# A change to a kernel

A Trainium2 kernel in raw Bass. Each change is traced through the code before it is run; then its result is given, and at the end why.

## The inputs

The reference program's inputs, by name, type and shape:

~~~text
r_dense_features: float32 [2048, 128]
ids: int32 [2048, 26]
tbl_0: float32 [1000, 128]
tbl_1: float32 [1000, 128]
tbl_2: float32 [1000, 128]
tbl_3: float32 [1000, 128]
tbl_4: float32 [1250, 128]
tbl_5: float32 [1250, 128]
tbl_6: float32 [125000, 128]
tbl_7: float32 [1000, 128]
tbl_8: float32 [1000, 128]
tbl_9: float32 [1000, 128]
tbl_10: float32 [1250, 128]
tbl_11: float32 [12500, 128]
tbl_12: float32 [1000, 128]
tbl_13: float32 [1000, 128]
tbl_14: float32 [1250, 128]
tbl_15: float32 [12500, 128]
tbl_16: float32 [1250, 128]
tbl_17: float32 [1000, 128]
tbl_18: float32 [1250, 128]
tbl_19: float32 [1000, 128]
tbl_20: float32 [1250, 128]
tbl_21: float32 [12500, 128]
tbl_22: float32 [1250, 128]
tbl_23: float32 [1000, 128]
tbl_24: float32 [1000, 128]
tbl_25: float32 [12500, 128]
W_top1: float32 [607, 512]
b_top1: float32 [512]
W_top2: float32 [512, 256]
b_top2: float32 [256]
W_top3: float32 [256, 1]
~~~

## The kernel

This version passes the check below.

~~~python
import concourse.bass as bass
from concourse import mybir
from contextlib import ExitStack
P = 128
D = 128
BATCH = 2048
TILES = BATCH // P
TURNS = TILES // 2
SPAN = 2 * P
TABLES = 26
SLOTS = TABLES + 1
LOOKUP_TABLES = [0, 1, 2, 3, 7, 8, 9]
LOOKUPS = len(LOOKUP_TABLES)
LOOKUP_ROWS = 1000
BLOCK = 125
BLOCKS = LOOKUP_ROWS // BLOCK
COUPLES = -(-LOOKUPS // 2)
HOTS = 4
HOT_WAIT = [LOOKUPS - max(u for u in range(LOOKUPS) if u % HOTS == t) for t in range(HOTS)]
HOT_WAIT = [w + t for t, w in enumerate(HOT_WAIT)] + [HOTS] * (LOOKUPS - HOTS)
GATHER_TABLES = [t for t in range(TABLES) if t not in LOOKUP_TABLES]
GATHERS = len(GATHER_TABLES)
ROW_SLOTS = 1 + GATHERS
PACK = 4
PACKS = -(-ROW_SLOTS // PACK)
QUADS = 4
GROUPS = P // QUADS
HALF = GROUPS // 2
GRAM_COLS = SLOTS - 1
COLS = 7
TERMS = COLS + 1
HIDDEN1, HIDDEN2 = 512, 256
CHUNKS1, CHUNKS2 = HIDDEN1 // P, HIDDEN2 // P
STEPS = CHUNKS1 + CHUNKS2 + 1
WIDTH = BLOCKS * D
IN_VECT = SPAN * SLOTS // WIDTH
W_PLACES = 3
ITEMS = LOOKUPS + TERMS
assert LOOKUPS - IN_VECT == 1 and WIDTH == 2 * HIDDEN1
T_PACKS = [[2, 3], [2, 3, 4]]
BANK_ORDER = ([("lookup", t) for t in range(HOTS)] + [("pack", 0, k) for k in T_PACKS[0]]
              + [("lookup", t) for t in range(HOTS, LOOKUPS)] + [("pack", 1, k) for k in T_PACKS[1]])
assert len(BANK_ORDER) % 2 == 0 and COUPLES % 2 == 0
def build(nc, dense, ids, lookup_ids, gather_tables, lookup_tables, w_terms, b1, w2, b2, w3, out):
    fp32, f32r, i32 = mybir.dt.float32, mybir.dt.float32r, mybir.dt.int32
    ACT = mybir.ActivationFunctionType
    ALU = mybir.AluOpType
    with ExitStack() as ctx:
        def sbuf(name, shape, dtype=fp32):
            return ctx.enter_context(nc.sbuf_tensor(name, shape, dtype))
        def psum(name, shape):
            return ctx.enter_context(nc.psum_tensor(name, shape, fp32))
        def sem(name):
            return ctx.enter_context(nc.semaphore(name))
        idx = [sbuf(f"idx{b}", [P, TABLES], i32) for b in range(2)]
        rows = [sbuf(f"rows{b}", [P, ROW_SLOTS, D]) for b in range(2)]
        vecT = sbuf("vecT", [P, SPAN, SLOTS])
        terms_high = sbuf("terms_high", [P, TERMS, SPAN], f32r)
        terms_low = sbuf("terms_low", [P, TERMS, SPAN], f32r)
        h2 = sbuf("h2", [P, CHUNKS2, SPAN])
        y = sbuf("y", [1, SPAN])
        w1_high = sbuf("w1_high", [P, TERMS, HIDDEN1], f32r)
        w1_low = sbuf("w1_low", [P, TERMS, HIDDEN1], f32r)
        w_dense = sbuf("w_dense", [P, HIDDEN1])
        w2s = sbuf("w2s", [P, CHUNKS1, HIDDEN2])
        w3s = sbuf("w3s", [P, CHUNKS2])
        b1s = sbuf("b1s", [P, CHUNKS1])
        b2s = sbuf("b2s", [P, CHUNKS2])
        ident = sbuf("ident", [P, P])
        table_high = [sbuf(f"table_high{t}", [BLOCK, BLOCKS, D], f32r) for t in range(LOOKUPS)]
        table_low = [sbuf(f"table_low{t}", [BLOCK, BLOCKS, D], f32r) for t in range(LOOKUPS)]
        onehot = [sbuf(f"onehot{n}", [BLOCK, BLOCKS, SPAN], f32r) for n in range(HOTS)]
        row_number = sbuf("row_number", [P, BLOCKS])
        lids = sbuf("lids", [LOOKUPS, SPAN], i32)
        lidf = sbuf("lidf", [LOOKUPS, SPAN], f32r)
        pick = sbuf("pick", [LOOKUPS, LOOKUPS, P], f32r)
        terms = sbuf("terms", [P, TERMS, P])
        h1 = sbuf("h1", [P, CHUNKS1, SPAN])
        psT = [psum(f"psT{n}", [P, 512]) for n in range(2)]
        psI = [psum(f"psI{n}", [P, 512]) for n in range(2)]
        psG = [psum(f"psG{n}", [P, 512]) for n in range(2)]
        psM = [psum(f"psM{n}", [P, 512]) for n in range(2)]
        idx_in = [sem(f"idx_in{b}") for b in range(2)]
        dense_in = [sem(f"dense_in{b}") for b in range(2)]
        gathered = [sem(f"gathered{b}") for b in range(2)]
        gathering = sem("gathering")
        constants_in = sem("constants_in")
        lids_in = sem("lids_in")
        lids_taken = sem("lids_taken")
        item_in = [sem(f"item_in{n}") for n in range(ITEMS)]
        ident_zeroed = sem("ident_zeroed")
        ident_ready = sem("ident_ready")
        row_number_ready = sem("row_number_ready")
        pick_ready = sem("pick_ready")
        w_dense_ready = sem("w_dense_ready")
        item_high = sem("item_high")
        item_low = sem("item_low")
        terms_zeroed = sem("terms_zeroed")
        ids_spread = sem("ids_spread")
        onehot_ready = sem("onehot_ready")
        looked_up = sem("looked_up")
        lookup_moved = sem("lookup_moved")
        pack_ready = sem("pack_ready")
        packs_moved = [sem("even_packs_moved"), sem("odd_packs_moved")]
        gram_ready = sem("gram_ready")
        gram_moved = sem("gram_moved")
        terms_high_ready = sem("terms_high_ready")
        terms_low_ready = sem("terms_low_ready")
        mlp_ready = sem("mlp_ready")
        mlp_moved = sem("mlp_moved")
        y_stored = sem("y_stored")
        block = ctx.enter_context(nc.Block())
        def bank(*use):
            if use in BANK_ORDER:
                return psT[BANK_ORDER.index(use) % 2]
            return psG[use[2] % 2]
        def pack_slots(k):
            return min(PACK, ROW_SLOTS - k * PACK)
        def item(n):
            flat = "p j n -> p (j n)"
            if n < LOOKUPS:
                if n < IN_VECT:
                    raw = vecT[0:BLOCK, :, :].rearrange("p s v -> p (s v)")[:, n * WIDTH:(n + 1) * WIDTH]
                else:
                    raw = h1[0:BLOCK, :, :].rearrange(flat)
                return raw, table_high[n][:, :, :].rearrange(flat), table_low[n][:, :, :].rearrange(flat)
            w = n - LOOKUPS
            return w_dense[:, :] if w == COLS else w_place(w), w1_high[:, w, :], w1_low[:, w, :]
        def w_place(w):
            half = CHUNKS1 // 2
            place = [h1[:, 0:half, :], h1[:, half:CHUNKS1, :], h2[:, :, :]][w % W_PLACES]
            return place.rearrange("p j n -> p (j n)")
        @block.sync
        def _(sp):
            def load_idx(turn, b):
                sp.dma_start(idx[b][:, :], ids[bass.ds(turn * SPAN + b * P, P), :]).then_inc(idx_in[b], 16)
            def load_dense(turn, b):
                sp.dma_start(rows[b][:, 0, :], dense[bass.ds(turn * SPAN + b * P, P), :]).then_inc(dense_in[b], 16)
            def load_lids(turn):
                sp.dma_start(lids[:, :], lookup_ids[:, bass.ds(turn * SPAN, SPAN)]).then_inc(lids_in, 16)
            load_idx(0, 0)
            load_lids(0)
            load_idx(0, 1)
            load_dense(0, 0)
            load_dense(0, 1)
            for n in range(ITEMS):
                if n < LOOKUPS:
                    src = lookup_tables[n].rearrange("(k p) d -> p k d", p=BLOCK)
                    sp.dma_start(item(n)[0].rearrange("p (k d) -> p k d", k=BLOCKS), src).then_inc(item_in[n], 16)
                else:
                    w = n - LOOKUPS
                    if w == COLS:
                        sp.dma_start(w_dense[:, :], w_terms[:, w, :]).then_inc(item_in[n], 16)
                        w += 1
                    if w != W_PLACES - 1:
                        sp.wait_ge(item_low, LOOKUPS + max(0, w - W_PLACES + 1))
                    sp.dma_start(w_place(w), w_terms[:, w, :]).then_inc(item_in[n], 16)
                if n == LOOKUPS - 1:
                    sp.wait_ge(lids_taken, 1)
                    load_lids(1)
                    sp.wait_ge(gathered[0], 16 * GATHERS)
                    load_idx(1, 0)
            def loads(turn, more, first=False):
                for b in range(2):
                    if not (b == 0 and first):
                        sp.wait_ge(gathered[b], turn * (16 * GATHERS))
                        load_idx(turn, b)
                    sp.wait_ge(pack_ready, turn * (2 * PACKS) - (1 - b) * PACKS)
                    load_dense(turn, b)
                    if b == 0 and more:
                        sp.wait_ge(lids_taken, turn + 1)
                        load_lids(turn + 1)
            loads(1, True, True)
            with sp.Fori(2, TURNS - 1) as turn:
                loads(turn, True)
            loads(TURNS - 1, False)
        @block.gpsimd
        def _(pool):
            def gather(b):
                for s, t in enumerate(gather_tables):
                    f = GATHER_TABLES[s]
                    pool.indirect_dma_start(
                        out=rows[b][:, 1 + s, :], out_offset=None, in_=t,
                        in_offset=bass.IndirectOffsetOnAxis(ap=idx[b][:, f:f + 1], axis=0),
                    ).then_inc(gathered[b], 16)
            pool.memset(ident[:, :], 0.0).then_inc(ident_zeroed, 1)
            pool.iota(row_number[:, :], pattern=[[BLOCK, BLOCKS]], base=0, channel_multiplier=1,
                      allow_small_or_imprecise_dtypes=True).then_inc(row_number_ready, 1)
            pool.memset(terms[:, :, :], 0.0).then_inc(terms_zeroed, 1)
            pool.wait_ge(ident_zeroed, 1)
            pool.affine_select(out=ident[:, :], in_=ident[:, :], compare_op=ALU.not_equal, fill=1.0,
                               base=0, pattern=[[-1, P]], channel_multiplier=1).then_inc(ident_ready, 1)
            pool.wait_ge(idx_in[0], 16)
            gather(0)
            pool.wait_ge(idx_in[1], 16)
            gather(1)
            with pool.Fori(1, TURNS) as turn:
                for b in range(2):
                    pool.wait_ge(idx_in[b], turn * 16 + 16)
                    pool.wait_ge(pack_ready, turn * (2 * PACKS) - (1 - b) * PACKS)
                    pool.sem_inc(gathering, 1)
                    gather(b)
        @block.tensor
        def _(pe):
            def spread_ids(turn, q, first=False):
                if q >= 2:
                    pe.wait_ge(onehot_ready, turn * LOOKUPS + 2 * (q - 1))
                elif not first:
                    pe.wait_ge(onehot_ready, turn * LOOKUPS - (LOOKUPS - 2 * (COUPLES - 1) if q == 0 else 0))
                for n in range(min(2, LOOKUPS - 2 * q)):
                    last = pe.matmul(psI[q % 2][:, n * SPAN:(n + 1) * SPAN], pick[:, 2 * q + n, :],
                                     lidf[:, :], start=True, stop=True)
                last.then_inc(ids_spread, 1)
            def wait_packs(turn, b, n):
                odd = (n - 1) % 2
                each = PACKS // 2 if odd else -(-PACKS // 2)
                pe.wait_ge(packs_moved[odd], turn * (2 * each) + b * each + (n + 1) // 2)
            def bank_empty(turn, *use, first=False):
                if use not in BANK_ORDER:
                    b, k = use[1:]
                    if k >= PACK:
                        wait_packs(turn, b, k - PACK + 1)
                    elif b == 1 or not first:
                        pe.wait_ge(gram_moved, turn * 4 + 2 * b - 1 + k % 2)
                    return
                at = BANK_ORDER.index(use) - 2
                if at >= 0:
                    before = BANK_ORDER[at]
                    if before[0] == "lookup":
                        pe.wait_ge(lookup_moved, turn * LOOKUPS + before[1] + 1)
                    else:
                        wait_packs(turn, before[1], before[2] + 1)
            def look_up(turn, t, first=False):
                bank_empty(turn, "lookup", t)
                if first:
                    pe.wait_ge(item_low, t + 1)
                pe.wait_ge(onehot_ready, turn * LOOKUPS + t + 1)
                o = bank("lookup", t)[:, 0:SPAN]
                for k in range(BLOCKS):
                    hot = onehot[t % HOTS][:, k, :]
                    pe.matmul(o, table_high[t][:, k, :], hot, start=k == 0, stop=False)
                    last = pe.matmul(o, table_low[t][:, k, :], hot, start=False, stop=k == BLOCKS - 1)
                last.then_inc(looked_up, 1)
            def transpose(turn, b, first=False):
                pe.wait_ge(gathered[b], turn * (16 * GATHERS) + 16 * GATHERS)
                pe.wait_ge(dense_in[b], turn * 16 + 16)
                for k in range(PACKS):
                    bank_empty(turn, "pack", b, k, first=first)
                    for s in range(pack_slots(k)):
                        last = pe.transpose(bank("pack", b, k)[:, s * P:(s + 1) * P],
                                            rows[b][:, k * PACK + s, :], ident[:, :])
                    last.then_inc(pack_ready, 1)
            def gram(turn, b, half):
                if half == 0:
                    wait_packs(turn, b, PACKS - 1)
                    wait_packs(turn, b, PACKS)
                    pe.wait_ge(lookup_moved, turn * LOOKUPS + LOOKUPS)
                for g in range(HALF):
                    for s in range(QUADS):
                        at = b * P + GROUPS * s + HALF * half + g
                        last = pe.matmul(
                            psG[half][32 * s:32 * s + SLOTS, g * GRAM_COLS:(g + 1) * GRAM_COLS],
                            vecT[:, at, :], vecT[:, at, 1:SLOTS], start=True, stop=True)
                last.then_inc(gram_ready, 1)
            def layer1(m, c):
                if c == 0:
                    pe.wait_ge(terms_high_ready, m * 2 + 2)
                if c >= 2:
                    pe.wait_ge(mlp_moved, m * STEPS + c - 1)
                w = slice(c * P, (c + 1) * P)
                o = psM[c % 2][:, 0:SPAN]
                for j in range(TERMS):
                    pe.matmul(o, w1_high[:, j, w], terms_high[:, j, :], start=j == 0, stop=False)
                    pe.matmul(o, w1_low[:, j, w], terms_high[:, j, :], start=False, stop=False)
                if c == 0:
                    pe.wait_ge(terms_low_ready, m * 2 + 2)
                for j in range(TERMS):
                    last = pe.matmul(o, w1_high[:, j, w], terms_low[:, j, :], start=False, stop=j == TERMS - 1)
                last.then_inc(mlp_ready, 1)
            def layer2(m, c):
                pe.wait_ge(mlp_moved, m * STEPS + CHUNKS1)
                for k in range(CHUNKS1):
                    last = pe.matmul(psM[c % 2][:, 0:SPAN], w2s[:, k, c * P:(c + 1) * P], h1[:, k, :],
                                     start=k == 0, stop=k == CHUNKS1 - 1)
                last.then_inc(mlp_ready, 1)
            def layer3(m):
                pe.wait_ge(mlp_moved, m * STEPS + CHUNKS1 + CHUNKS2)
                for k in range(CHUNKS2):
                    last = pe.matmul(psM[0][0:1, 0:SPAN], w3s[:, k:k + 1], h2[:, k, :],
                                     start=k == 0, stop=k == CHUNKS2 - 1)
                last.then_inc(mlp_ready, 1)
            pe.wait_ge(pick_ready, 1)
            pe.wait_ge(lids_taken, 1)
            spread_ids(0, 0, True)
            spread_ids(0, 1, True)
            look_up(0, 0, True)
            look_up(0, 1, True)
            spread_ids(0, 2)
            look_up(0, 2, True)
            look_up(0, 3, True)
            spread_ids(0, 3)
            pe.wait_ge(ident_ready, 1)
            transpose(0, 0, True)
            for t in range(HOTS, LOOKUPS):
                look_up(0, t, True)
            pe.wait_ge(lids_taken, 2)
            spread_ids(1, 0)
            spread_ids(1, 1)
            gram(0, 0, 0)
            gram(0, 0, 1)
            transpose(0, 1)
            spread_ids(1, 2)
            gram(0, 1, 0)
            gram(0, 1, 1)
            spread_ids(1, 3)
            pe.wait_ge(item_low, ITEMS)
            pe.wait_ge(constants_in, 16 * 4)
            def turn_up_to_packs(turn, more):
                for t in range(HOTS):
                    look_up(turn, t)
                transpose(turn, 0)
                look_up(turn, 4)
                layer1(turn - 1, 0)
                look_up(turn, 5)
                if more:
                    pe.wait_ge(lids_taken, turn + 2)
                    spread_ids(turn + 1, 0)
                layer1(turn - 1, 1)
                look_up(turn, 6)
                if more:
                    spread_ids(turn + 1, 1)
                gram(turn, 0, 0)
                layer1(turn - 1, 2)
                gram(turn, 0, 1)
                layer1(turn - 1, 3)
                transpose(turn, 1)
            with pe.Fori(1, TURNS - 1) as turn:
                turn_up_to_packs(turn, True)
                layer2(turn - 1, 0)
                spread_ids(turn + 1, 2)
                gram(turn, 1, 0)
                layer2(turn - 1, 1)
                gram(turn, 1, 1)
                spread_ids(turn + 1, 3)
                layer3(turn - 1)
            last_turn = TURNS - 1
            turn_up_to_packs(last_turn, False)
            gram(last_turn, 1, 0)
            gram(last_turn, 1, 1)
            for m in range(last_turn - 1, last_turn + 1):
                if m == last_turn:
                    pe.wait_ge(mlp_moved, m * STEPS)
                    for c in range(CHUNKS1):
                        layer1(m, c)
                for c in range(CHUNKS2):
                    layer2(m, c)
                layer3(m)
        @block.vector
        def _(dve):
            def pack(turn, b, first=False):
                if not first:
                    dve.wait_ge(gram_moved, turn * 4 - 2 + 2 * b)
                for k in range(0, PACKS, 2):
                    n = pack_slots(k)
                    dve.wait_ge(pack_ready, turn * (2 * PACKS) + b * PACKS + k + 1)
                    dve.tensor_copy(vecT[:, b * P:(b + 1) * P, k * PACK:k * PACK + n],
                                    bank("pack", b, k)[:, 0:n * P].rearrange("d (s p) -> d p s", s=n))\
                       .then_inc(packs_moved[0], 1)
            def make_onehot(turn, t, first=False):
                dve.wait_ge(ids_spread, turn * COUPLES + t // 2 + 1)
                if not first:
                    dve.wait_ge(looked_up, turn * LOOKUPS + t + 1 - HOT_WAIT[t])
                for k in range(BLOCKS):
                    last = dve.tensor_scalar(onehot[t % HOTS][:, k, :],
                                             psI[(t // 2) % 2][0:BLOCK, (t % 2) * SPAN:(t % 2 + 1) * SPAN],
                                             row_number[0:BLOCK, k:k + 1], None, ALU.is_equal)
                last.then_inc(onehot_ready, 1)
            def low_item(n):
                raw, high, low = item(n)
                if n == ITEMS - 1:
                    dve.wait_ge(item_in[n], 2 * 16)
                    dve.tensor_tensor(w_dense[:, :], w_dense[:, :], w_place(COLS + 1), ALU.add)\
                       .then_inc(w_dense_ready, 1)
                dve.wait_ge(item_high, n + 1)
                dve.tensor_tensor(low, raw, high.bitcast(fp32), ALU.subtract).then_inc(item_low, 1)
            def low_terms(tile, b):
                dve.wait_ge(terms_high_ready, tile + 1)
                at = slice(b * P, (b + 1) * P)
                dve.tensor_tensor(terms_low[:, :, at], terms[:, :, :], terms_high[:, :, at].bitcast(fp32),
                                  ALU.subtract).then_inc(terms_low_ready, 1)
            dve.wait_ge(ident_ready, 1)
            dve.tensor_copy(pick[:, :, :],
                            ident[0:LOOKUPS, 0:LOOKUPS].unsqueeze(2).to_broadcast([LOOKUPS, LOOKUPS, P]))\
               .then_inc(pick_ready, 1)
            dve.wait_ge(lids_in, 16)
            dve.tensor_copy(lidf[:, :], lids[:, :]).then_inc(lids_taken, 1)
            dve.wait_ge(row_number_ready, 1)
            for t in range(HOTS - 1):
                make_onehot(0, t, True)
                low_item(t)
            make_onehot(0, HOTS - 1, True)
            for t in range(HOTS - 1, LOOKUPS):
                low_item(t)
            make_onehot(0, 4)
            pack(0, 0, True)
            make_onehot(0, 5)
            for n in range(LOOKUPS, LOOKUPS + 3):
                low_item(n)
            make_onehot(0, 6)
            for n in range(LOOKUPS + 3, LOOKUPS + 6):
                low_item(n)
            make_onehot(1, 0)
            for n in range(LOOKUPS + 6, ITEMS):
                low_item(n)
            make_onehot(1, 1)
            pack(0, 1, True)
            low_terms(0, 0)
            make_onehot(1, 2)
            make_onehot(1, 3)
            def one_turn(turn, more):
                make_onehot(turn, 4)
                make_onehot(turn, 5)
                pack(turn, 0)
                low_terms(turn * 2 - 1, 1)
                make_onehot(turn, 6)
                if more:
                    make_onehot(turn + 1, 0)
                    make_onehot(turn + 1, 1)
                    make_onehot(turn + 1, 2)
                pack(turn, 1)
                low_terms(turn * 2, 0)
            with dve.Fori(1, TURNS - 1) as turn:
                one_turn(turn, True)
                make_onehot(turn + 1, 3)
            one_turn(TURNS - 1, False)
            low_terms(TURNS * 2 - 1, 1)
        @block.scalar
        def _(act):
            def take_lids(turn):
                act.wait_ge(lids_in, turn * 16 + 16)
                act.wait_ge(ids_spread, turn * COUPLES)
                act.activation(lidf[:, :], lids[:, :], ACT.Copy).then_inc(lids_taken, 1)
            def high_item(n):
                raw, high, _ = item(n)
                if n == ITEMS - 1:
                    act.wait_ge(w_dense_ready, 1)
                else:
                    act.wait_ge(item_in[n], 16)
                act.activation(high, raw, ACT.Copy).then_inc(item_high, 1)
            def move_lookup(turn, t):
                act.wait_ge(looked_up, turn * LOOKUPS + t + 1)
                act.activation(vecT[:, :, ROW_SLOTS + t], bank("lookup", t)[:, 0:SPAN], ACT.Copy)\
                   .then_inc(lookup_moved, 1)
            def pack(turn, b):
                for k in range(1, PACKS, 2):
                    n = pack_slots(k)
                    act.wait_ge(pack_ready, turn * (2 * PACKS) + b * PACKS + k + 1)
                    act.activation(vecT[:, b * P:(b + 1) * P, k * PACK:k * PACK + n],
                                   bank("pack", b, k)[:, 0:n * P].rearrange("d (s p) -> d p s", s=n), ACT.Copy)\
                       .then_inc(packs_moved[1], 1)
            def spread(turn, b, half, first=False):
                if half == 0 and not first:
                    act.wait_ge(terms_low_ready, turn * 2 + b)
                act.wait_ge(gram_ready, turn * 4 + 2 * b + half + 1)
                if half == 0:
                    act.activation(terms[:, COLS, :], vecT[:, b * P:(b + 1) * P, 0], ACT.Copy)
                for r in range(QUADS):
                    n = min(COLS, GRAM_COLS - COLS * r)
                    for s in range(QUADS):
                        at = GROUPS * s + HALF * half
                        last = act.activation(
                            terms[32 * r:32 * r + SLOTS, 0:n, at:at + HALF],
                            psG[half][32 * s:32 * s + SLOTS, 0:HALF * GRAM_COLS]
                            .rearrange("f (g v) -> f v g", v=GRAM_COLS)[:, COLS * r:COLS * r + n, :], ACT.Copy)
                last.then_inc(gram_moved, 1)
            def high_terms(turn, b, first=False):
                act.wait_ge(gram_moved, turn * 4 + 2 * b + 2)
                if not first:
                    act.wait_ge(mlp_ready, (turn - 1) * STEPS + CHUNKS1)
                act.activation(terms_high[:, :, b * P:(b + 1) * P], terms[:, :, :], ACT.Copy)\
                   .then_inc(terms_high_ready, 1)
            def relu1(m, c):
                act.wait_ge(mlp_ready, m * STEPS + c + 1)
                act.activation(h1[:, c, :], psM[c % 2][:, 0:SPAN], ACT.Relu, bias=b1s[:, c:c + 1])\
                   .then_inc(mlp_moved, 1)
            def relu2(m, c):
                act.wait_ge(mlp_ready, m * STEPS + CHUNKS1 + c + 1)
                act.activation(h2[:, c, :], psM[c % 2][:, 0:SPAN], ACT.Relu, bias=b2s[:, c:c + 1])\
                   .then_inc(mlp_moved, 1)
            def store_y(m):
                act.wait_ge(mlp_ready, m * STEPS + STEPS)
                act.wait_ge(y_stored, m * 16 + 16)
                act.activation(y[:, :], psM[0][0:1, 0:SPAN], ACT.Copy).then_inc(mlp_moved, 1)
                act.wait_ge(mlp_moved, m * STEPS + STEPS)
                act.dma_start(out[:, bass.ds(m * SPAN, SPAN)], y[:, :]).then_inc(y_stored, 16)
            act.sem_inc(y_stored, 16)
            act.dma_start(w3s[:, :], w3).then_inc(constants_in, 16)
            act.dma_start(b1s[:, :], b1).then_inc(constants_in, 16)
            act.dma_start(b2s[:, :], b2).then_inc(constants_in, 16)
            act.dma_start(w2s[:, :, :], w2.rearrange("(k p) n -> p k n", p=P)).then_inc(constants_in, 16)
            for n in range(LOOKUPS):
                high_item(n)
            act.wait_ge(item_low, IN_VECT)
            for t in range(HOTS):
                move_lookup(0, t)
            take_lids(1)
            pack(0, 0)
            move_lookup(0, 4)
            for n in range(LOOKUPS, LOOKUPS + 3):
                high_item(n)
            move_lookup(0, 5)
            for n in range(LOOKUPS + 3, LOOKUPS + 6):
                high_item(n)
            move_lookup(0, 6)
            act.wait_ge(constants_in, 16 * 4)
            act.wait_ge(terms_zeroed, 1)
            spread(0, 0, 0, True)
            spread(0, 0, 1)
            for n in range(LOOKUPS + 6, ITEMS):
                high_item(n)
            high_terms(0, 0, True)
            pack(0, 1)
            spread(0, 1, 0)
            spread(0, 1, 1)
            high_terms(0, 1, True)
            def turn_up_to_packs(turn, more):
                pack(turn, 0)
                move_lookup(turn, 4)
                if more:
                    take_lids(turn + 1)
                relu1(turn - 1, 0)
                move_lookup(turn, 5)
                relu1(turn - 1, 1)
                move_lookup(turn, 6)
                spread(turn, 0, 0)
                relu1(turn - 1, 2)
                spread(turn, 0, 1)
                relu1(turn - 1, 3)
                high_terms(turn, 0)
                pack(turn, 1)
            for t in range(HOTS):
                move_lookup(1, t)
            with act.Fori(1, TURNS - 1) as turn:
                turn_up_to_packs(turn, True)
                relu2(turn - 1, 0)
                spread(turn, 1, 0)
                relu2(turn - 1, 1)
                spread(turn, 1, 1)
                high_terms(turn, 1)
                move_lookup(turn + 1, 0)
                store_y(turn - 1)
                for t in range(1, HOTS):
                    move_lookup(turn + 1, t)
            last_turn = TURNS - 1
            turn_up_to_packs(last_turn, False)
            spread(last_turn, 1, 0)
            spread(last_turn, 1, 1)
            high_terms(last_turn, 1)
            for m in range(last_turn - 1, last_turn + 1):
                if m == last_turn:
                    for c in range(CHUNKS1):
                        relu1(m, c)
                for c in range(CHUNKS2):
                    relu2(m, c)
                store_y(m)
            act.wait_ge(y_stored, 16 * (TURNS + 1))
def kernel(**inputs):
    import numpy as np
    import concourse.bacc as bacc
    from concourse.bass_utils import run_bass_kernel_spmd
    nc = bacc.Bacc("TRN2", target_bir_lowering=False, num_devices=1)
    arrays = {}
    def give(name, a):
        a = np.ascontiguousarray(a)
        arrays[name] = a
        return nc.dram_tensor(name, a.shape, mybir.dt.from_np(a.dtype), kind="ExternalInput").ap()
    vector_of_slot = [0] + [1 + t for t in GATHER_TABLES + LOOKUP_TABLES]
    w1 = np.asarray(inputs["W_top1"])
    n_pairs = SLOTS * (SLOTS - 1) // 2
    row_of_pair = {}
    for f in range(SLOTS):
        for g in range(f + 1, SLOTS):
            row_of_pair[f, g] = D + len(row_of_pair)
    w_terms = np.zeros((P, COLS + 2, HIDDEN1), w1.dtype)
    for f in range(SLOTS):
        for g in range(f + 1, SLOTS):
            r, j = divmod(g - 1, COLS)
            u, v = sorted((vector_of_slot[f], vector_of_slot[g]))
            w_terms[32 * r + f, j] = w1[row_of_pair[u, v]]
    w_terms[:, COLS] = w1[:D]
    w_terms[:, COLS + 1] = w1[D + n_pairs:]
    ids = np.asarray(inputs["ids"])
    out = nc.dram_tensor("y_out", (1, BATCH), mybir.dt.float32, kind="ExternalOutput").ap()
    build(nc,
          give("dense", inputs["r_dense_features"]), give("ids", ids),
          give("lookup_ids", ids[:, LOOKUP_TABLES].T),
          [give(f"tbl_{t}", inputs[f"tbl_{t}"]) for t in GATHER_TABLES],
          [give(f"tbl_{t}", inputs[f"tbl_{t}"]) for t in LOOKUP_TABLES],
          give("w_terms", w_terms),
          give("b1", np.asarray(inputs["b_top1"]).reshape(CHUNKS1, P).T),
          give("w2", inputs["W_top2"]),
          give("b2", np.asarray(inputs["b_top2"]).reshape(CHUNKS2, P).T),
          give("w3", np.asarray(inputs["W_top3"]).reshape(CHUNKS2, P).T),
          out)
    r = run_bass_kernel_spmd(nc, [arrays], core_ids=[0])
    return r.results[0]["y_out"].reshape(BATCH, 1)
~~~

## The check

Each version is built for the chip and then run in the instruction-level simulator with its race detector on. The run must end, and the outputs must be finite and agree with the reference within bounds. A version can fail by a data race, a semaphore race, a deadlock, NaN or inf, wrong values, a read of memory that it has not written, or a refusal by the build. The simulator fills memory that was never written with NaN and refuses most reads of bytes that still belong to an earlier tile.

## Change 1, to the kernel above

~~~diff
--- before.py
+++ after.py
@@ -9,6 +9,8 @@
 SPAN = 2 * P
 TABLES = 26
 SLOTS = TABLES + 1
+TWICE = 4
+PLACES = SLOTS + TWICE
 LOOKUP_TABLES = [0, 1, 2, 3, 7, 8, 9]
 LOOKUPS = len(LOOKUP_TABLES)
 LOOKUP_ROWS = 1000
@@ -26,17 +28,33 @@
 QUADS = 4
 GROUPS = P // QUADS
 HALF = GROUPS // 2
-GRAM_COLS = SLOTS - 1
-COLS = 7
+ROWS = P // QUADS
+TOP = ROWS // 2
+COLS = 5
 TERMS = COLS + 1
+WHOLE_MOVES = [(2, 0, 0, 1, 5, PLACES), (3, 0, 5, 1, 2, PLACES), (3, 2, 23, 1, 3, PLACES),
+               (0, 0, 13, 1, 5, PLACES), (1, 0, 18, 1, 5, PLACES)]
+TOP_MOVES = [(3, 0, 12, 14, 2, TOP), (2, 0, 7, 1, 5, TOP)]
+LAST_MOVE = (3, 1, 5, 1, 2, 6)
+def pair_places():
+    place = {}
+    for r, to, col, step, count, rows in WHOLE_MOVES + TOP_MOVES + [LAST_MOVE]:
+        for n in range(count):
+            for p in range(rows):
+                place[ROWS * r + p, to + n] = (p % SLOTS, col + n * step)
+    of_pair = {}
+    for at, (f, g) in place.items():
+        if f != g:
+            of_pair[min(f, g), max(f, g)] = at
+    assert len(of_pair) == SLOTS * (SLOTS - 1) // 2
+    return of_pair
 HIDDEN1, HIDDEN2 = 512, 256
 CHUNKS1, CHUNKS2 = HIDDEN1 // P, HIDDEN2 // P
 STEPS = CHUNKS1 + CHUNKS2 + 1
 WIDTH = BLOCKS * D
-IN_VECT = SPAN * SLOTS // WIDTH
-W_PLACES = 3
+W_PLACES = 5
 ITEMS = LOOKUPS + TERMS
-assert LOOKUPS - IN_VECT == 1 and WIDTH == 2 * HIDDEN1
+assert LOOKUPS * WIDTH <= SPAN * PLACES
 T_PACKS = [[2, 3], [2, 3, 4]]
 BANK_ORDER = ([("lookup", t) for t in range(HOTS)] + [("pack", 0, k) for k in T_PACKS[0]]
               + [("lookup", t) for t in range(HOTS, LOOKUPS)] + [("pack", 1, k) for k in T_PACKS[1]])
@@ -54,11 +72,11 @@
             return ctx.enter_context(nc.semaphore(name))
         idx = [sbuf(f"idx{b}", [P, TABLES], i32) for b in range(2)]
         rows = [sbuf(f"rows{b}", [P, ROW_SLOTS, D]) for b in range(2)]
-        vecT = sbuf("vecT", [P, SPAN, SLOTS])
+        vecT = sbuf("vecT", [P, SPAN, PLACES])
         terms_high = sbuf("terms_high", [P, TERMS, SPAN], f32r)
         terms_low = sbuf("terms_low", [P, TERMS, SPAN], f32r)
         h2 = sbuf("h2", [P, CHUNKS2, SPAN])
-        y = sbuf("y", [1, SPAN])
+        y = sbuf("y", [P, 2])
         w1_high = sbuf("w1_high", [P, TERMS, HIDDEN1], f32r)
         w1_low = sbuf("w1_low", [P, TERMS, HIDDEN1], f32r)
         w_dense = sbuf("w_dense", [P, HIDDEN1])
@@ -76,6 +94,7 @@
         pick = sbuf("pick", [LOOKUPS, LOOKUPS, P], f32r)
         terms = sbuf("terms", [P, TERMS, P])
         h1 = sbuf("h1", [P, CHUNKS1, SPAN])
+        w_room = sbuf("w_room", [P, CHUNKS1, SPAN])
         psT = [psum(f"psT{n}", [P, 512]) for n in range(2)]
         psI = [psum(f"psI{n}", [P, 512]) for n in range(2)]
         psG = [psum(f"psG{n}", [P, 512]) for n in range(2)]
@@ -95,7 +114,8 @@
         w_dense_ready = sem("w_dense_ready")
         item_high = sem("item_high")
         item_low = sem("item_low")
-        terms_zeroed = sem("terms_zeroed")
+        whole_moved = sem("whole_moved")
+        tops_moved = sem("tops_moved")
         ids_spread = sem("ids_spread")
         onehot_ready = sem("onehot_ready")
         looked_up = sem("looked_up")
@@ -119,16 +139,14 @@
         def item(n):
             flat = "p j n -> p (j n)"
             if n < LOOKUPS:
-                if n < IN_VECT:
-                    raw = vecT[0:BLOCK, :, :].rearrange("p s v -> p (s v)")[:, n * WIDTH:(n + 1) * WIDTH]
-                else:
-                    raw = h1[0:BLOCK, :, :].rearrange(flat)
+                raw = vecT[0:BLOCK, :, :].rearrange("p s v -> p (s v)")[:, n * WIDTH:(n + 1) * WIDTH]
                 return raw, table_high[n][:, :, :].rearrange(flat), table_low[n][:, :, :].rearrange(flat)
             w = n - LOOKUPS
             return w_dense[:, :] if w == COLS else w_place(w), w1_high[:, w, :], w1_low[:, w, :]
         def w_place(w):
             half = CHUNKS1 // 2
-            place = [h1[:, 0:half, :], h1[:, half:CHUNKS1, :], h2[:, :, :]][w % W_PLACES]
+            place = [h1[:, 0:half, :], h1[:, half:CHUNKS1, :], h2[:, :, :], w_room[:, 0:half, :],
+                     w_room[:, half:CHUNKS1, :]][w % W_PLACES]
             return place.rearrange("p j n -> p (j n)")
         @block.sync
         def _(sp):
@@ -152,8 +170,8 @@
                     if w == COLS:
                         sp.dma_start(w_dense[:, :], w_terms[:, w, :]).then_inc(item_in[n], 16)
                         w += 1
-                    if w != W_PLACES - 1:
-                        sp.wait_ge(item_low, LOOKUPS + max(0, w - W_PLACES + 1))
+                    if w >= W_PLACES:
+                        sp.wait_ge(item_low, LOOKUPS + w - W_PLACES + 1)
                     sp.dma_start(w_place(w), w_terms[:, w, :]).then_inc(item_in[n], 16)
                 if n == LOOKUPS - 1:
                     sp.wait_ge(lids_taken, 1)
@@ -186,7 +204,6 @@
             pool.memset(ident[:, :], 0.0).then_inc(ident_zeroed, 1)
             pool.iota(row_number[:, :], pattern=[[BLOCK, BLOCKS]], base=0, channel_multiplier=1,
                       allow_small_or_imprecise_dtypes=True).then_inc(row_number_ready, 1)
-            pool.memset(terms[:, :, :], 0.0).then_inc(terms_zeroed, 1)
             pool.wait_ge(ident_zeroed, 1)
             pool.affine_select(out=ident[:, :], in_=ident[:, :], compare_op=ALU.not_equal, fill=1.0,
                                base=0, pattern=[[-1, P]], channel_multiplier=1).then_inc(ident_ready, 1)
@@ -213,13 +230,15 @@
                 last.then_inc(ids_spread, 1)
             def wait_packs(turn, b, n):
                 odd = (n - 1) % 2
-                each = PACKS // 2 if odd else -(-PACKS // 2)
-                pe.wait_ge(packs_moved[odd], turn * (2 * each) + b * each + (n + 1) // 2)
+                each = (PACKS + 1) // 2
+                pe.wait_ge(packs_moved[odd], turn * (2 * each) + b * each + (n + 1) // 2 + odd)
             def bank_empty(turn, *use, first=False):
                 if use not in BANK_ORDER:
                     b, k = use[1:]
                     if k >= PACK:
                         wait_packs(turn, b, k - PACK + 1)
+                        if k == PACK:
+                            pe.wait_ge(packs_moved[1], turn * (PACKS + 1) + b * (PACKS + 1) // 2 + 1)
                     elif b == 1 or not first:
                         pe.wait_ge(gram_moved, turn * 4 + 2 * b - 1 + k % 2)
                     return
@@ -259,8 +278,8 @@
                     for s in range(QUADS):
                         at = b * P + GROUPS * s + HALF * half + g
                         last = pe.matmul(
-                            psG[half][32 * s:32 * s + SLOTS, g * GRAM_COLS:(g + 1) * GRAM_COLS],
-                            vecT[:, at, :], vecT[:, at, 1:SLOTS], start=True, stop=True)
+                            psG[half][ROWS * s:ROWS * s + PLACES, g * SLOTS:(g + 1) * SLOTS],
+                            vecT[:, at, :], vecT[:, at, 0:SLOTS], start=True, stop=True)
                 last.then_inc(gram_ready, 1)
             def layer1(m, c):
                 if c == 0:
@@ -285,9 +304,10 @@
                 last.then_inc(mlp_ready, 1)
             def layer3(m):
                 pe.wait_ge(mlp_moved, m * STEPS + CHUNKS1 + CHUNKS2)
-                for k in range(CHUNKS2):
-                    last = pe.matmul(psM[0][0:1, 0:SPAN], w3s[:, k:k + 1], h2[:, k, :],
-                                     start=k == 0, stop=k == CHUNKS2 - 1)
+                for n in range(2):
+                    for k in range(CHUNKS2):
+                        last = pe.matmul(psM[0][:, n:n + 1], h2[:, k, n * P:(n + 1) * P], w3s[:, k:k + 1],
+                                         start=k == 0, stop=k == CHUNKS2 - 1)
                 last.then_inc(mlp_ready, 1)
             pe.wait_ge(pick_ready, 1)
             pe.wait_ge(lids_taken, 1)
@@ -325,10 +345,10 @@
                 if more:
                     pe.wait_ge(lids_taken, turn + 2)
                     spread_ids(turn + 1, 0)
-                layer1(turn - 1, 1)
                 look_up(turn, 6)
                 if more:
                     spread_ids(turn + 1, 1)
+                layer1(turn - 1, 1)
                 gram(turn, 0, 0)
                 layer1(turn - 1, 2)
                 gram(turn, 0, 1)
@@ -407,10 +427,10 @@
             for n in range(LOOKUPS, LOOKUPS + 3):
                 low_item(n)
             make_onehot(0, 6)
-            for n in range(LOOKUPS + 3, LOOKUPS + 6):
+            for n in range(LOOKUPS + 3, LOOKUPS + 5):
                 low_item(n)
             make_onehot(1, 0)
-            for n in range(LOOKUPS + 6, ITEMS):
+            for n in range(LOOKUPS + 5, ITEMS):
                 low_item(n)
             make_onehot(1, 1)
             pack(0, 1, True)
@@ -452,10 +472,11 @@
                 act.activation(vecT[:, :, ROW_SLOTS + t], bank("lookup", t)[:, 0:SPAN], ACT.Copy)\
                    .then_inc(lookup_moved, 1)
             def pack(turn, b):
-                for k in range(1, PACKS, 2):
+                for k in [0] + list(range(1, PACKS, 2)):
                     n = pack_slots(k)
+                    to = k * PACK or SLOTS
                     act.wait_ge(pack_ready, turn * (2 * PACKS) + b * PACKS + k + 1)
-                    act.activation(vecT[:, b * P:(b + 1) * P, k * PACK:k * PACK + n],
+                    act.activation(vecT[:, b * P:(b + 1) * P, to:to + n],
                                    bank("pack", b, k)[:, 0:n * P].rearrange("d (s p) -> d p s", s=n), ACT.Copy)\
                        .then_inc(packs_moved[1], 1)
             def spread(turn, b, half, first=False):
@@ -464,15 +485,25 @@
                 act.wait_ge(gram_ready, turn * 4 + 2 * b + half + 1)
                 if half == 0:
                     act.activation(terms[:, COLS, :], vecT[:, b * P:(b + 1) * P, 0], ACT.Copy)
-                for r in range(QUADS):
-                    n = min(COLS, GRAM_COLS - COLS * r)
-                    for s in range(QUADS):
-                        at = GROUPS * s + HALF * half
-                        last = act.activation(
-                            terms[32 * r:32 * r + SLOTS, 0:n, at:at + HALF],
-                            psG[half][32 * s:32 * s + SLOTS, 0:HALF * GRAM_COLS]
-                            .rearrange("f (g v) -> f v g", v=GRAM_COLS)[:, COLS * r:COLS * r + n, :], ACT.Copy)
-                last.then_inc(gram_moved, 1)
+                def move(quadrants, moves):
+                    for r, to, col, step, count, rows in moves:
+                        for s in quadrants:
+                            at = GROUPS * s + HALF * half
+                            gram = psG[half][ROWS * s:ROWS * s + rows, 0:HALF * SLOTS]\
+                                .rearrange("f (g v) -> f v g", v=SLOTS)
+                            last = act.activation(
+                                terms[ROWS * r:ROWS * r + rows, to:to + count, at:at + HALF],
+                                gram[:, col:col + (count - 1) * step + 1:step, :], ACT.Copy)
+                    return last
+                quadrants = range(QUADS)
+                done = turn * 4 + 2 * b + half + 1
+                move(quadrants, WHOLE_MOVES[:3]).then_inc(whole_moved, 1)
+                move(quadrants, WHOLE_MOVES[3:4])
+                act.wait_ge(whole_moved, done)
+                move(quadrants, TOP_MOVES).then_inc(tops_moved, 1)
+                move(quadrants, WHOLE_MOVES[4:])
+                act.wait_ge(tops_moved, done)
+                move(quadrants, [LAST_MOVE]).then_inc(gram_moved, 1)
             def high_terms(turn, b, first=False):
                 act.wait_ge(gram_moved, turn * 4 + 2 * b + 2)
                 if not first:
@@ -490,9 +521,9 @@
             def store_y(m):
                 act.wait_ge(mlp_ready, m * STEPS + STEPS)
                 act.wait_ge(y_stored, m * 16 + 16)
-                act.activation(y[:, :], psM[0][0:1, 0:SPAN], ACT.Copy).then_inc(mlp_moved, 1)
+                act.activation(y[:, :], psM[0][:, 0:2], ACT.Copy).then_inc(mlp_moved, 1)
                 act.wait_ge(mlp_moved, m * STEPS + STEPS)
-                act.dma_start(out[:, bass.ds(m * SPAN, SPAN)], y[:, :]).then_inc(y_stored, 16)
+                act.dma_start(out[:, bass.ds(m * 2, 2)], y[:, :]).then_inc(y_stored, 16)
             act.sem_inc(y_stored, 16)
             act.dma_start(w3s[:, :], w3).then_inc(constants_in, 16)
             act.dma_start(b1s[:, :], b1).then_inc(constants_in, 16)
@@ -500,7 +531,7 @@
             act.dma_start(w2s[:, :, :], w2.rearrange("(k p) n -> p k n", p=P)).then_inc(constants_in, 16)
             for n in range(LOOKUPS):
                 high_item(n)
-            act.wait_ge(item_low, IN_VECT)
+            act.wait_ge(item_low, LOOKUPS)
             for t in range(HOTS):
                 move_lookup(0, t)
             take_lids(1)
@@ -509,14 +540,13 @@
             for n in range(LOOKUPS, LOOKUPS + 3):
                 high_item(n)
             move_lookup(0, 5)
-            for n in range(LOOKUPS + 3, LOOKUPS + 6):
+            for n in range(LOOKUPS + 3, LOOKUPS + 5):
                 high_item(n)
             move_lookup(0, 6)
             act.wait_ge(constants_in, 16 * 4)
-            act.wait_ge(terms_zeroed, 1)
             spread(0, 0, 0, True)
             spread(0, 0, 1)
-            for n in range(LOOKUPS + 6, ITEMS):
+            for n in range(LOOKUPS + 5, ITEMS):
                 high_item(n)
             high_terms(0, 0, True)
             pack(0, 1)
@@ -530,8 +560,8 @@
                     take_lids(turn + 1)
                 relu1(turn - 1, 0)
                 move_lookup(turn, 5)
+                move_lookup(turn, 6)
                 relu1(turn - 1, 1)
-                move_lookup(turn, 6)
                 spread(turn, 0, 0)
                 relu1(turn - 1, 2)
                 spread(turn, 0, 1)
@@ -582,15 +612,13 @@
         for g in range(f + 1, SLOTS):
             row_of_pair[f, g] = D + len(row_of_pair)
     w_terms = np.zeros((P, COLS + 2, HIDDEN1), w1.dtype)
-    for f in range(SLOTS):
-        for g in range(f + 1, SLOTS):
-            r, j = divmod(g - 1, COLS)
-            u, v = sorted((vector_of_slot[f], vector_of_slot[g]))
-            w_terms[32 * r + f, j] = w1[row_of_pair[u, v]]
+    for (f, g), (partition, column) in pair_places().items():
+        u, v = sorted((vector_of_slot[f], vector_of_slot[g]))
+        w_terms[partition, column] = w1[row_of_pair[u, v]]
     w_terms[:, COLS] = w1[:D]
     w_terms[:, COLS + 1] = w1[D + n_pairs:]
     ids = np.asarray(inputs["ids"])
-    out = nc.dram_tensor("y_out", (1, BATCH), mybir.dt.float32, kind="ExternalOutput").ap()
+    out = nc.dram_tensor("y_out", (P, TILES), mybir.dt.float32, kind="ExternalOutput").ap()
     build(nc,
           give("dense", inputs["r_dense_features"]), give("ids", ids),
           give("lookup_ids", ids[:, LOOKUP_TABLES].T),
@@ -603,4 +631,4 @@
           give("w3", np.asarray(inputs["W_top3"]).reshape(CHUNKS2, P).T),
           out)
     r = run_bass_kernel_spmd(nc, [arrays], core_ids=[0])
-    return r.results[0]["y_out"].reshape(BATCH, 1)
+    return r.results[0]["y_out"].T.reshape(BATCH, 1)
~~~

### Trace

1. The diff, hunk by hunk.
 - Constants: `TWICE = 4`, `PLACES = 31`, `ROWS = 32`, `TOP = 16`, `COLS` 7 to 5, `TERMS` 8 to 6, the move lists and `pair_places`. `IN_VECT` goes, `W_PLACES` is 5, `ITEMS` is 13.
 - Buffers: `vecT` has 31 slots, `y` is `[P, 2]`, `w_room` is new.
 - Semaphores: `terms_zeroed` goes, `whole_moved` and `tops_moved` come.
 - `item`/`w_place`: all seven raw tables lie in `vecT`; five weight places.
 - SP: the wait before weight loads changes.
 - Pool: the memset of `terms` goes.
 - PE: `wait_packs`, `bank_empty`, gram shape, `layer3` operands, order of `layer1(turn-1, 1)` and `look_up(turn, 6)`.
 - DVE: item ranges.
 - ACT: an extra copy of pack 0, new `spread`, `store_y` shape, item ranges, `move_lookup` order.
 - Host: weight placement, output shape.

2. Space. `vecT` grows 4096 B per partition and `w_room` adds 4096. `terms_high` and `terms_low` lose 2048 each, `w1_high` and `w1_low` 4096 each, `terms` 1024, `y` about 1016. The sum falls.

3. Raw tables. 7 * 1024 = 7168 elements fit in 256 * 31 = 7936. Could a lookup write over a raw table still being read? ACT now has `act.wait_ge(item_low, LOOKUPS)` before the first `move_lookup`, and each `low_item` follows its `high_item`. DVE's `pack(0, 0, True)` follows its own seven low items. Closed by that wait.

4. Weight places. w = 0..4 go to five distinct places without a wait; no table uses `h1` any more. At w = 5, `w_dense` is loaded and w becomes 6: the wait is `item_low >= 7 + 6 - 5 + 1 = 9`, meaning w = 1 is done, and 6 % 5 = 1 is its place. DVE waits `item_in[12] >= 32` for both loads. This is right.

5. Pack counts. PACKS = 5. DVE moves k = 0, 2, 4, three increments of `packs_moved[0]`. ACT moves k = 0, 1, 3, three of `packs_moved[1]`. `each` is 3. `wait_packs` with n = 2 asks 2 from ACT, with n = 4 asks 3; n = 1, 3, 5 ask 1, 2, 3 from DVE. For turn 7, b = 1 the bases are 42 + 3. For pack (0, 4), in `psG[0]`, PE waits DVE's pack 0 and `turn * 6 + 0 + 1` from ACT, so both readers of pack 0 have finished. Pack (1, 4) lies in psT by `BANK_ORDER`. The counts hold.

6. Do two engines touch one PSUM bank at once? Both `pack` functions wait `pack_ready >= ... + k + 1` with k = 0 and then read `psG[0]`: DVE into slots 0..3, ACT into 27..30. Nothing orders the two reads. The Trainium skill's PSUM page states that a ScalarE read with a VectorE read on one bank and quadrant raises `PSUM_COLLISION`. In the old code pack 0 had DVE alone. This is a hardware hazard on schedules where the reads overlap. The reads share no written byte, so whether the race detector reports it is not shown. It stays as a possible finding.

7. Gram. Output is partitions 32s..32s+30, columns 27g..27g+26; 16 * 27 = 432 columns fit a bank. Stationary is 31 columns, moving 27. Quadrant starts are legal. `gram(…, 0)` waits all packs, including ACT's copy, and all lookups.

8. Moves in `spread`. First three: partitions 64..94 columns 0..4, 96..126 columns 0..1, 96..126 columns 2..4. Then 0..30 columns 0..4. After `whole_moved`: 96..111 columns 0..1, where `12:27:14` gives 12 and 26, and 64..79 columns 0..4. Then 32..62. After `tops_moved`: 96..101 columns 1..2. For turn 0, b = 0, half = 0, `done` is 1; each semaphore rises once per spread, so the last target is 7 * 4 + 2 + 1 + 1 = 32. Overwrites wait for what they overwrite, ScalarE's queue being strict FIFO. The order is sound, and `pair_places` replays the moves in the same order of overwriting and asserts that all 351 pairs are present.

9. Who now writes every byte of `terms`? The removed line was `pool.memset(terms[:, :, :], 0.0)`. Column COLS = 5 is written on all 128 partitions by the copy from `vecT[:, ..., 0]`. Columns 0..4 are written on 0..30, 32..62, 64..94 and 96..126. Partitions 31, 63, 95 and 127 have no writer in columns 0..4: `rows` is at most PLACES = 31 while a quadrant is ROWS = 32. No other instruction writes `terms`.

10. Who reads them? `high_terms` reads `terms[:, :, :]`, all 128 partitions, into `terms_high`; `low_terms` reads `terms[:, :, :]` too. Does a zero weight hide it? `w_terms` is zero at partition 31 columns 0..4, but `layer1` contracts all 128 partitions, and zero times NaN is NaN. The memory starts as NaN. The first such read is `high_terms(0, 0, True)`, on every schedule.

11. Remaining places. `layer3` puts sample n * 128 + p at `psM[0][p, n]`; the second `start` clears bits, not data, so column 0 stays. `store_y` writes columns 2m and 2m + 1 of `[P, 16]`, and `.T.reshape` restores the order. PE runs `look_up(turn, 6)` before `layer1(turn-1, 1)` and ACT moves them in the same order. `spread_ids(turn+1, 1)` needs `make_onehot(turn, 6)`, which `look_up(turn, 6)` needed already. DVE and ACT item ranges are both 7..9, 10..11, 12. No cycle appears.

12. Weighing. The missing writer of partitions 31, 63, 95 and 127 is certain on every schedule; the shared read of `psG[0]` comes earlier but its report is uncertain. The forecast is NaN, with the never-written read as its cause and a bank conflict as the next likeliest report.

Verdict before the run: it produces NaN or inf (chance of passing: 4 in 100).

### Result

The version failed with a data race.

~~~text
PsumBankConflict: PSUM bank conflict (core 0): Activation READ(psG0) and the earlier DVE READ(psG0) both use PSUM bank 4, partitions 0-31, and nothing orders them: the earlier instruction is DVE instruction #50 and engine Activation is only synchronized with DVE instructions through #41.
Prior Instruction I-2189 : DVE TensorCopy wait:S[pack_ready]>=1 out=[dt.float32@vecT_set:[[7936, 128], [31, 128], [1, 4]]] in=[dt.float32@psG0_set:[[512, 128], [1, 128], [128, 4]]]  update:S[even_packs_moved]++1
Current Instruction I-2505 : ACT Activation wait:S[pack_ready]>=1 out=[dt.float32@vecT_set+27:[[7936, 128], [31, 128], [1, 4]]] in=[dt.float32@psG0_set:[[512, 128], [1, 128], [128, 4]], 0, 1, 0] func=ActivationFunctionType.Copy  update:S[odd_packs_moved]++1
~~~

## Trying a fix

Step 6 found it: Activation I-2505 and DVE I-2189 both wait `pack_ready` >= 1, then read `psG0`, bank 4; ACT knows DVE only through #41, not #50. ACT must wait for DVE's pack-0 increment. Steps 9 and 10's unwritten `terms` partitions need their memset and wait back.

~~~diff
--- before.py
+++ after.py
@@ -115,4 +115,5 @@
         item_high = sem("item_high")
         item_low = sem("item_low")
+        terms_zeroed = sem("terms_zeroed")
         whole_moved = sem("whole_moved")
         tops_moved = sem("tops_moved")
@@ -205,4 +206,5 @@
             pool.iota(row_number[:, :], pattern=[[BLOCK, BLOCKS]], base=0, channel_multiplier=1,
                       allow_small_or_imprecise_dtypes=True).then_inc(row_number_ready, 1)
+            pool.memset(terms[:, :, :], 0.0).then_inc(terms_zeroed, 1)
             pool.wait_ge(ident_zeroed, 1)
             pool.affine_select(out=ident[:, :], in_=ident[:, :], compare_op=ALU.not_equal, fill=1.0,
@@ -476,4 +478,6 @@
                     n = pack_slots(k)
                     to = k * PACK or SLOTS
+                    if k == 0:
+                        act.wait_ge(packs_moved[0], turn * (PACKS + 1) + b * (PACKS + 1) // 2 + 1)
                     act.wait_ge(pack_ready, turn * (2 * PACKS) + b * PACKS + k + 1)
                     act.activation(vecT[:, b * P:(b + 1) * P, to:to + n],
@@ -545,4 +549,5 @@
             move_lookup(0, 6)
             act.wait_ge(constants_in, 16 * 4)
+            act.wait_ge(terms_zeroed, 1)
             spread(0, 0, 0, True)
             spread(0, 0, 1)
~~~

DVE adds 3 per pack call, so 6 * turn + 3 * b + 1 counts exactly its pack-0 read, and ACT reads `psG[0]` afterwards. DVE's pack-0 copy needs nothing that ACT issues after that point, so no cycle appears. The memset gives partitions 31, 63, 95 and 127 finite values before the first spread. The risk left is a fault in the new moves or shapes that the conflict hid. Chance of passing: 85 in 100.

The patched version passed the check.

The patched version passed; it was not run on a chip. The wait cures the unordered read of `psG[0]` and keeps both copies; it gives up the overlap of ACT's copy of pack 0 with DVE's, which the bank does not allow. The `terms` memset and its wait went in with it, so no run tested them alone, and no run showed the unwritten read of step 10. Giving both copies of pack 0 to one engine, with the `packs_moved` counts changed to match, would also remove the conflict.

## Why change 1 failed

The rule that decides is on the Trainium skill's PSUM page: two engines may not use one bank × quadrant at the same time, reads against reads included. A shared wait on the producer, `pack_ready`, leaves its two readers unordered. Before the change, DVE alone read pack 0, so no second reader needed ordering.

A chip would be harmed where the reads overlap: that page reports `PSUM_COLLISION` and wrong data for ScalarE-read with VectorE-read.

The trace in hindsight. Step 6 found the exact pair, then kept it only "as a possible finding", because "whether the race detector reports it is not shown". The PSUM page, which the step itself cites, includes reads against reads, and the run counts such an unordered pair as a data race. That the reads "share no written byte" has no bearing. Step 12 then put NaN ahead of a pair that nothing orders and that is met first; a detector that goes by ordering needs no overlap in time, so the pair was not merely possible.

Steps 9 and 10 describe a second fault that the code supports, but the failing run stopped before showing it, and no run had the wait for DVE without the memset. The counts in steps 2, 5 and 8 recount correctly.

To carry over. When a change gives a second engine a copy out of a PSUM tile that another engine already reads, look for an ordering between the two readers: a shared wait on the producer does not order them. Accesses by two different engines to one bank and quadrant, reads or writes, conflict unless something orders them.
